# A change to a kernel

A Trainium2 kernel in Tile for eight cores. Each change is traced through the code before it is run; then its result is given, and at the end why.

## The reference

~~~python
import numpy as np
import jax
import jax.numpy as jnp
def _softmax(x, axis=-1):
    return jax.nn.softmax(x, axis=axis)
def _gelu(x):
    return jax.nn.gelu(x, approximate=True)
def _silu(x):
    return jax.nn.silu(x)
def _sigmoid(x):
    return jax.nn.sigmoid(x)
def _layernorm(x, axis=-1, eps=1e-05):
    m = jnp.mean(x, axis=axis, keepdims=True)
    v = jnp.var(x, axis=axis, keepdims=True)
    return (x - m) / jnp.sqrt(v + eps)
def _scatter_add(tgt, idx, src, axis=0):
    return tgt.at[idx].add(src)
def _segment_sum(src, seg, n):
    return jax.ops.segment_sum(src, seg, n)
kernel_name = 'mk_adj_resnorm_d2_adj_r2_fd17ea'
def setup_float32(seed: int=0):
    np.random.seed(seed)
    _w = jnp.asarray
    def _rec_inputs():
        import jax
        import jax.numpy as jnp
        _gk = jax.random.key(0)
        x = -0.000125 + 0.9999 * jax.random.normal(jax.random.fold_in(_gk, 1), (8, 1024, 256), jnp.float32)
        _a = jax.random.bernoulli(jax.random.fold_in(_gk, 2), 0.00390625, (1024, 1024))
        _af = _a.astype(jnp.float32)
        adj = _af
        return (x, adj)
    x, adj = _rec_inputs()
    def _L0_gnn_setup():
        import jax, jax.numpy as jnp
        import numpy as np
        ALPHA = 0.2
        key = jax.random.key(0)
        k0, k1, k2, k3 = jax.random.split(key, 4)
        B, N, C, F = (64, 512, 256, 256)
        x = jax.random.normal(k0, (B, N, C), dtype=jnp.float32)
        W = jax.random.normal(k1, (C, F), dtype=jnp.float32) * (1.414 / np.sqrt(C + F))
        a = jax.random.normal(k2, (2 * F, 1), dtype=jnp.float32) * (1.414 / np.sqrt(2 * F + 1))
        beta = jnp.ones((1,), dtype=jnp.float32)
        mask = (jax.random.uniform(k3, (N, N)) < 0.3).astype(jnp.float32)
        return {'x': x, 'W': W, 'a': a, 'beta': beta, 'mask': mask}
    _L0_gnn_all = _L0_gnn_setup()
    _L0_gnn_in = {k: v for k, v in _L0_gnn_all.items() if k in ('W', 'a', 'beta')}
    del _L0_gnn_all
    def _L1_gnn_setup():
        import jax, jax.numpy as jnp
        import numpy as np
        B, N, F_IN, F_OUT = (16, 1024, 256, 256)
        key = jax.random.key(0)
        k1, k2, k3 = jax.random.split(key, 3)
        x = jax.random.normal(k1, (B, N, F_IN), dtype=jnp.float32)
        adj = jax.random.uniform(k2, (N, N), dtype=jnp.float32)
        bound = np.sqrt(6.0 / F_OUT)
        weight = jax.random.uniform(k3, (F_IN, F_OUT), dtype=jnp.float32, minval=-bound, maxval=bound)
        bias = jnp.zeros((F_OUT,), dtype=jnp.float32)
        return {'x': x, 'adj': adj, 'weight': weight, 'bias': bias}
    _L1_gnn_all = _L1_gnn_setup()
    _L1_gnn_in = {k: v for k, v in _L1_gnn_all.items() if k in ('weight', 'bias')}
    del _L1_gnn_all
    return {'x': x, 'adj': adj, 'L0_gnn_W': _L0_gnn_in['W'], 'L0_gnn_a': _L0_gnn_in['a'], 'L0_gnn_beta': _L0_gnn_in['beta'], 'L1_gnn_weight': _L1_gnn_in['weight'], 'L1_gnn_bias': _L1_gnn_in['bias']}
def reference_float32(x, adj, L0_gnn_W, L0_gnn_a, L0_gnn_beta, L1_gnn_weight, L1_gnn_bias):
    import jax
    import jax.numpy as jnp
    def _L0_gnn_ref(x, W, a, beta, mask):
        import jax, jax.numpy as jnp
        import numpy as np
        ALPHA = 0.2
        F_ = W.shape[1]
        h = jnp.einsum('bnc,cf->bnf', x, W)
        a1, a2 = (a[:F_, 0], a[F_:, 0])
        s1 = jnp.einsum('bnf,f->bn', h, a1)
        s2 = jnp.einsum('bnf,f->bn', h, a2)
        e = jax.nn.leaky_relu(s1[:, :, None] + s2[:, None, :], negative_slope=ALPHA)
        e = e * mask[None, :, :]
        att = jax.nn.softmax(e, axis=2)
        h_prime = jnp.einsum('bij,bjf->bif', att, h)
        return jax.nn.elu(h_prime + beta * h)
    def _L1_gnn_ref(x, adj, weight, bias):
        import jax, jax.numpy as jnp
        import numpy as np
        B, N, F_IN, F_OUT = (16, 1024, 256, 256)
        deg = adj.sum(axis=1)
        deg_inv_sqrt = jnp.where(deg > 0, jax.lax.rsqrt(deg), 0.0)
        norm_adj = adj * deg_inv_sqrt[:, None] * deg_inv_sqrt[None, :]
        support = jnp.einsum('bni,io->bno', x, weight)
        output = jnp.einsum('nm,bmo->bno', norm_adj, support)
        return output + bias
    x = _layernorm(x + _L0_gnn_ref(x, L0_gnn_W, L0_gnn_a, L0_gnn_beta, adj), axis=-1)
    x = _layernorm(x + _L1_gnn_ref(x, adj, L1_gnn_weight, L1_gnn_bias), axis=-1)
    return x
_drawn_inputs = setup_float32
def setup_float32(seed=0):
    import zlib
    import numpy as np
    out = dict(_drawn_inputs(seed))
    spreads = {'L1_gnn_bias': (0.0, 0.1)}
    factors = {'L0_gnn_a': 6.23}
    for name, (base, spread) in spreads.items():
        noise = np.random.default_rng([zlib.crc32(name.encode()), seed]).standard_normal(out[name].shape)
        drawn = base * np.exp(spread * noise) if base else spread * noise
        out[name] = jnp.asarray(drawn.astype(out[name].dtype))
    for name, factor in factors.items():
        out[name] = (out[name] * factor).astype(out[name].dtype)
    return out
def setup_inputs():
    return {k: jnp.asarray(v).astype(jnp.bfloat16) for k, v in setup_float32(0).items()}
def reference(**inputs):
    out = reference_float32(**{k: v.astype(jnp.float32) for k, v in inputs.items()})
    return jax.tree.map(lambda v: v.astype(jnp.bfloat16), out)
~~~

## The kernel

This version passes the check below.

~~~python
import concourse.bass as bass
import concourse.tile as tile
from concourse import libnrt, mybir
F32 = mybir.dt.float32
BF16 = mybir.dt.bfloat16
ACT = mybir.ActivationFunctionType
ALU = mybir.AluOpType
AX = mybir.AxisListType
ALPHA = 0.2
EPS = 1e-5
NB = 2
P = 128
F = 256
IT = 4
JT = 8
def input_shard_spec():
    return {
        "x": (("core_a", "core_b"), None, None),
        "adj": ("hbm", None),
    }
def _core(arm, rank):
    logical = int(arm.logical)
    target = logical - logical % 8 + rank
    phys = libnrt.logical_to_physical_core_id(target, arm.node_id_4)
    pa = libnrt.PhysicalAddress.from_phys(phys, node_id=arm.node_id_4)
    return pa, libnrt.get_dma_mask_from_physical(arm.pa.phys, pa.phys)
def kernel(tc: tile.TileContext, ins: dict, outs: list) -> None:
    nc = tc.nc
    x, adj = ins["x"], ins["adj"]
    out = outs[0]
    pid = nc.sync.partition_id()
    half = pid & 1
    own0 = half * 512
    oth0 = 512 - half * 512
    from contextlib import ExitStack
    with ExitStack() as st:
        const = st.enter_context(tc.tile_pool(name="const", bufs=1))
        data = st.enter_context(tc.tile_pool(name="data", bufs=1))
        work = st.enter_context(tc.tile_pool(name="work", bufs=2))
        small = st.enter_context(tc.tile_pool(name="small", bufs=4))
        ps_tr = st.enter_context(tc.tile_pool(name="ps_tr", bufs=2, space=bass.MemoryType.PSUM))
        ps_big = st.enter_context(tc.tile_pool(name="ps_big", bufs=1, space=bass.MemoryType.PSUM))
        ps_h = st.enter_context(tc.tile_pool(name="ps_h", bufs=1, space=bass.MemoryType.PSUM))
        ps_u = st.enter_context(tc.tile_pool(name="ps_u", bufs=2, space=bass.MemoryType.PSUM))
        xs = [data.tile([P, JT, F], BF16, name=f"xs{b}") for b in range(NB)]
        adjs = data.tile([P, IT, 2, 512], BF16, name="adjs")
        Wx = const.tile([P, 2, 258], BF16, name="Wx")
        W1 = const.tile([P, 2, F], BF16, name="W1")
        a_b = const.tile([P, 2, F], BF16, name="a_b")
        beta_b = const.tile([P, 1], BF16, name="beta_b")
        bias_b = const.tile([P, F], BF16, name="bias_b")
        starts = (own0, oth0)
        nc.scalar.dma_start(out=Wx[:, :, 0:F], in_=ins["L0_gnn_W"].rearrange("(k p) f -> p k f", p=P))
        nc.scalar.dma_start(
            out=a_b[:], in_=ins["L0_gnn_a"].rearrange("(k f) o -> o k f", k=2).broadcast_to([P, 2, F])
        )
        for hh in range(2):
            nc.sync.dma_start(
                out=xs[0][:, hh * 4 : hh * 4 + 4, :],
                in_=x[0, bass.ds(starts[hh], 512), :].rearrange("(p t) c -> p t c", t=4),
            )
        for hh in range(2):
            nc.sync.dma_start(
                out=adjs[:, :, hh, :],
                in_=adj[:, bass.ds(starts[hh], 512)].rearrange("(p t) j -> p t j", t=IT),
            )
        for hh in range(2):
            nc.sync.dma_start(
                out=xs[1][:, hh * 4 : hh * 4 + 4, :],
                in_=x[1, bass.ds(starts[hh], 512), :].rearrange("(p t) c -> p t c", t=4),
            )
        nc.scalar.dma_start(out=W1[:], in_=ins["L1_gnn_weight"].rearrange("(k p) f -> p k f", p=P))
        nc.scalar.dma_start(out=beta_b[:], in_=ins["L0_gnn_beta"].rearrange("(o u) -> o u", o=1).broadcast_to([P, 1]))
        nc.scalar.dma_start(out=bias_b[:], in_=ins["L1_gnn_bias"].rearrange("(o f) -> o f", o=1).broadcast_to([P, F]))
        from concourse.masks import make_identity
        ident = const.tile([P, P], BF16, name="ident")
        make_identity(nc, ident[:])
        ones = const.tile([P, 1], BF16, name="ones")
        nc.gpsimd.memset(ones[:], 1.0)
        mhalf = const.tile([P, IT], F32, name="mhalf")
        nc.gpsimd.memset(mhalf[:], -0.5)
        hx = [data.tile([P, JT, 257], BF16, name=f"hx{b}") for b in range(NB)]
        for b in range(NB):
            nc.gpsimd.memset(hx[b][:, :, 256:257], 1.0)
        wa = const.tile([P, 2, 2], F32, name="wa")
        for k in range(2):
            for u in range(2):
                junk = work.tile([P, F], F32, name="junk")
                nc.vector.tensor_tensor_reduce(
                    out=junk[:], in0=Wx[:, k, 0:F], in1=a_b[:, 1 - u, :], scale=1.0, scalar=0.0,
                    op0=ALU.mult, op1=ALU.add, accum_out=wa[:, k, u : u + 1],
                )
        nc.vector.tensor_copy(Wx[:, :, F : F + 2], wa[:])
        wa2b = const.tile([P, 2, P], BF16, name="wa2b")
        nc.vector.tensor_copy(wa2b[:], wa[:, :, 0:1].broadcast_to([P, 2, P]))
        aT = data.tile([P, JT, IT * P], BF16, name="aT")
        for jp in range(JT // 2):
            pt = ps_tr.tile([P, 2, IT * P], BF16, name="pt")
            for u in range(2):
                jt = jp * 2 + u
                hh, t = divmod(jt, 4)
                for it in range(IT):
                    nc.tensor.transpose(pt[:, u, it * P : (it + 1) * P], adjs[:, it, hh, t::4], ident[:])
            nc.vector.tensor_copy(aT[:, 2 * jp : 2 * jp + 2, :], pt[:])
        pd = ps_u.tile([P, 512], F32, name="pu")
        for it in range(IT):
            for jt in range(JT):
                nc.tensor.matmul(
                    pd[:, it : it + 1], lhsT=aT[:, jt, it * P : (it + 1) * P], rhs=ones[:],
                    start=jt == 0, stop=jt == JT - 1,
                )
        dinv = const.tile([P, IT], F32, name="dinv")
        dgt = const.tile([P, IT], F32, name="dgt")
        dcl = const.tile([P, IT], F32, name="dcl")
        nc.vector.tensor_scalar(out=dgt[:], in0=pd[:, 0:IT], scalar1=0.0, scalar2=None, op0=ALU.is_gt)
        nc.vector.tensor_scalar(out=dcl[:], in0=pd[:, 0:IT], scalar1=1e-30, scalar2=None, op0=ALU.max)
        nc.gpsimd.tensor_tensor(out=dcl[:], in0=dcl[:], in1=mhalf[:], op=ALU.pow)
        nc.gpsimd.tensor_tensor(out=dinv[:], in0=dcl[:], in1=dgt[:], op=ALU.mult)
        supp_own = [data.tile([P, IT, F], BF16, name=f"supp_own{b}") for b in range(NB)]
        supp_oth = [data.tile([P, IT, F], BF16, name=f"supp_oth{b}") for b in range(NB)]
        recv = [data.tile([P, 8, IT, F], BF16, name=f"recv{b}") for b in range(NB)]
        x1b = [data.tile([P, IT, F], BF16, name=f"x1b{b}") for b in range(NB)]
        of = [data.tile([P, IT, F], BF16, name=f"of{b}") for b in range(NB)]
        def stats(t4, mv):
            st6 = small.tile([P, IT, 6], F32, name="st6")
            for it in range(IT):
                nc.vector.bn_stats(out=st6[:, it, :], in_=t4[:, it, :])
                nc.vector.bn_aggr(out=mv[:, it, :], in_=st6[:, it, :])
            ve = small.tile([P, IT], F32, name="ve")
            rstd = small.tile([P, IT], F32, name="rstd")
            nc.vector.tensor_scalar(out=ve[:], in0=mv[:, :, 1], scalar1=EPS, scalar2=None, op0=ALU.add)
            nc.gpsimd.tensor_tensor(out=rstd[:], in0=ve[:], in1=mhalf[:], op=ALU.pow)
            return rstd
        def layer0(b):
            xT = work.tile([P, 2, JT * P], BF16, name="xT")
            for k in range(2):
                pt = ps_tr.tile([P, JT, P], BF16, name="pt")
                for jt in range(JT):
                    nc.tensor.transpose(pt[:, jt, :], xs[b][:, jt, k * P : (k + 1) * P], ident[:])
                nc.vector.tensor_copy(xT[:, k, :], pt[:].rearrange("p a b -> p (a b)"))
            s12 = work.tile([P, JT, 2], F32, name="s12")
            for jp in range(JT // 2):
                ph = ps_h.tile([P, 2, 512], F32, name="ph")
                for u in range(2):
                    jt = jp * 2 + u
                    for k in range(2):
                        nc.tensor.matmul(
                            ph[:, u, 0:258], lhsT=xT[:, k, jt * P : (jt + 1) * P], rhs=Wx[:, k, :],
                            start=k == 0, stop=k == 1,
                        )
                nc.scalar.copy(hx[b][:, 2 * jp : 2 * jp + 2, 0:F], ph[:, :, 0:F])
                nc.vector.tensor_copy(s12[:, 2 * jp : 2 * jp + 2, :], ph[:, :, 256:258])
            s2b = ps_big.tile([P, 2, 512], F32, name="s2b")
            for n in range(2):
                for k in range(2):
                    nc.tensor.matmul(
                        s2b[:, n, :], lhsT=wa2b[:, k, :], rhs=xT[:, k, n * 512 : (n + 1) * 512],
                        start=k == 0, stop=k == 1,
                    )
            bh = work.tile([P, IT, F], BF16, name="bh")
            nc.gpsimd.tensor_scalar(
                out=bh[:], in0=hx[b][:, 0:IT, 0:F], scalar1=beta_b[:], scalar2=None, op0=ALU.mult
            )
            PT = work.tile([P, JT, IT * P], BF16, name="PT")
            y4 = work.tile([P, IT, F], BF16, name="y4")
            for it in range(IT):
                z = work.tile([P, JT, P], F32, name="z")
                lr = work.tile([P, JT, P], F32, name="lr")
                nc.scalar.activation(
                    z[:], s2b[:].rearrange("p n (t q) -> p (n t) q", t=4), ACT.Identity, bias=s12[:, it, 1:2]
                )
                nc.vector.scalar_tensor_tensor(
                    out=lr[:], in0=z[:], scalar=ALPHA, in1=z[:], op0=ALU.mult, op1=ALU.max
                )
                e = work.tile([P, JT * P], F32, name="e")
                mx = small.tile([P, 1], F32, name="mx")
                adjv = adjs[:, it, :, :].rearrange("p h (q t) -> p h t q", t=4)
                for hh in range(2):
                    nc.vector.tensor_tensor(
                        out=e[:, hh * 512 : hh * 512 + 512].rearrange("p (t q) -> p t q", t=4),
                        in0=lr[:, hh * 4 : hh * 4 + 4, :], in1=adjv[:, hh], op=ALU.mult,
                    )
                nc.vector.tensor_reduce(out=mx[:], in_=e[:], axis=AX.X, op=ALU.max, negate=True)
                pr = work.tile([P, JT * P], BF16, name="pr")
                nc.scalar.activation(pr[:], e[:], ACT.Exp, bias=mx[:])
                pt = ps_tr.tile([P, JT, P], BF16, name="pt")
                for jt in range(JT):
                    nc.tensor.transpose(pt[:, jt, :], pr[:, jt * P : (jt + 1) * P], ident[:])
                nc.vector.tensor_copy(PT[:, :, it * P : (it + 1) * P], pt[:])
                pu = ps_u.tile([P, 512], F32, name="pu")
                for jt in range(JT):
                    nc.tensor.matmul(
                        pu[:, 0:257], lhsT=PT[:, jt, it * P : (it + 1) * P], rhs=hx[b][:, jt, :],
                        start=jt == 0, stop=jt == JT - 1,
                    )
                rl = small.tile([P, 1], F32, name="rl")
                nc.vector.reciprocal(out=rl[:], in_=pu[:, 256:257])
                nc.vector.scalar_tensor_tensor(
                    out=y4[:, it, :], in0=pu[:, 0:F], scalar=rl[:], in1=bh[:, it, :], op0=ALU.mult, op1=ALU.add
                )
            mn = work.tile([P, IT, F], BF16, name="mn")
            nc.vector.tensor_scalar(out=mn[:], in0=y4[:], scalar1=0.0, scalar2=None, op0=ALU.min)
            ex = work.tile([P, IT, F], BF16, name="ex")
            nc.scalar.activation(ex[:], mn[:], ACT.Exp)
            xr = work.tile([P, IT, F], BF16, name="xr")
            nc.vector.scalar_tensor_tensor(
                out=xr[:], in0=y4[:], scalar=0.0, in1=xs[b][:, 0:IT, :], op0=ALU.max, op1=ALU.add
            )
            t4 = work.tile([P, IT, F], F32, name="t4")
            nc.vector.tensor_tensor(out=t4[:], in0=xr[:], in1=ex[:], op=ALU.add)
            mv = small.tile([P, IT, 2], F32, name="mv")
            rstd = stats(t4, mv)
            x1 = work.tile([P, IT, F], BF16, name="x1")
            for it in range(IT):
                nc.vector.tensor_scalar(
                    out=x1[:, it, :], in0=t4[:, it, :], scalar1=mv[:, it, 0:1], scalar2=rstd[:, it : it + 1],
                    op0=ALU.subtract, op1=ALU.mult,
                )
            for it in range(IT):
                nc.gpsimd.tensor_tensor(out=x1b[b][:, it, :], in0=x1[:, it, :], in1=bias_b[:], op=ALU.add)
            pt = ps_tr.tile([P, 2, IT, P], BF16, name="pt")
            for k in range(2):
                for it in range(IT):
                    nc.tensor.transpose(pt[:, k, it, :], x1[:, it, k * P : (k + 1) * P], ident[:])
            x1T = work.tile([P, 2, IT, P], BF16, name="x1T")
            nc.vector.tensor_copy(x1T[:], pt[:])
            ph = ps_h.tile([P, 4, 256], F32, name="ph")
            for it in range(IT):
                for k in range(2):
                    nc.tensor.matmul(ph[:, it, :], lhsT=x1T[:, k, it, :], rhs=W1[:, k, :], start=k == 0, stop=k == 1)
            for it in range(IT):
                nc.scalar.activation(supp_own[b][:, it, :], ph[:, it, :], ACT.Copy, scale=dinv[:, it : it + 1])
        def layer1(b):
            v4 = work.tile([P, IT, F], F32, name="v4")
            for it in range(IT):
                pu = ps_u.tile([P, 512], F32, name="pu")
                for jt in range(JT):
                    rhs = supp_own[b][:, jt, :] if jt < 4 else supp_oth[b][:, jt - 4, :]
                    nc.tensor.matmul(
                        pu[:, 0:F], lhsT=aT[:, jt, it * P : (it + 1) * P], rhs=rhs, start=jt == 0, stop=jt == JT - 1
                    )
                nc.vector.scalar_tensor_tensor(
                    out=v4[:, it, :], in0=pu[:, 0:F], scalar=dinv[:, it : it + 1], in1=x1b[b][:, it, :],
                    op0=ALU.mult, op1=ALU.add,
                )
            mv = small.tile([P, IT, 2], F32, name="mv")
            rstd = stats(v4, mv)
            for it in range(IT):
                nc.vector.tensor_scalar(
                    out=of[b][:, it, :], in0=v4[:, it, :], scalar1=mv[:, it, 0:1], scalar2=rstd[:, it : it + 1],
                    op0=ALU.subtract, op1=ALU.mult,
                )
        with tc.collective(
            replica_groups=[list(range(8))],
            shared_outs=[*[s[:] for s in supp_oth], *[r[:] for r in recv]],
            sems=2 * NB,
        ) as cc:
            def exchange(b):
                for arm in tc.SwitchCoreId([mybir.EngineType.Pool], n=128):
                    pa, mask = _core(arm, (int(arm.logical) % 8) ^ 1)
                    cc.remote_dma(
                        supp_oth[b][:], supp_own[b][:], remote_sem=cc.sems[b],
                        pid=pa.pnc, routing_id=pa.rid, dma_engine_mask=mask,
                    )
                cc.wait_inc(cc.sems[b], 16, acquire=[supp_oth[b][:]])
            def gather(b):
                for arm in tc.SwitchCoreId([mybir.EngineType.Pool, mybir.EngineType.SP], n=128):
                    rank = int(arm.logical) % 8
                    if rank:
                        pa, mask = _core(arm, 0)
                        cc.remote_dma(
                            recv[b][:, rank], of[b][:], remote_sem=cc.sems[NB + b],
                            pid=pa.pnc, routing_id=pa.rid, dma_engine_mask=mask,
                        )
                    else:
                        total = sum(_core_mask_from(arm, r) for r in range(1, 8))
                        nc.sync.dma_start(out=dst(b, 0), in_=of[b][:])
                        cc.wait_inc(cc.sems[NB + b], total, acquire=[recv[b][:]])
                        for r in range(1, 8):
                            nc.sync.dma_start(out=dst(b, r), in_=recv[b][:, r])
            def dst(b, r):
                rows = out[2 * (r // 2) + b, (r % 2) * 512 : (r % 2) * 512 + 512, :]
                return rows.rearrange("(p t) f -> p t f", t=IT)
            layer0(0)
            exchange(0)
            layer0(1)
            exchange(1)
            layer1(0)
            gather(0)
            layer1(1)
            gather(1)
def _core_mask_from(arm, rank):
    logical = int(arm.logical)
    phys = libnrt.logical_to_physical_core_id(logical - logical % 8 + rank, arm.node_id_4)
    return bin(libnrt.get_dma_mask_from_physical(phys, arm.pa.phys)).count("1")
~~~

## The check

Each version is built for the chip and then run in the instruction-level simulator with its race detector on. The run must end, and the outputs must be finite and agree with the reference within bounds. A version can fail by a data race, a semaphore race, a deadlock, NaN or inf, wrong values, a read of memory that it has not written, or a refusal by the build. The simulator fills memory that was never written with NaN and refuses most reads of bytes that still belong to an earlier tile. Tile gives a tile its slot at its first write; tiles of one tag take their slots in the order in which the code first writes them, while other ready work may be reordered; a deadlock over slots is found when the kernel is built. The race detector takes semaphore waits and drains, with what follows from them, as order. Queue order serves between TensorE's matmuls and transposes, except in the row-tile case below; on another engine it does not order a compute instruction's write after an earlier compute instruction's read, whatever the distance. It also counts as data races, when nothing orders them, two engines on one PSUM bank and 32-partition quadrant, reads included; two matmuls from different row tiles of one tiling mode into one bank and quadrant; and two Pool instructions in which different Q7 cores both read or both write the same 16 partitions, the cores being counted from each operand's start partition. A wait on an engine's compute instruction covers its earlier compute instructions. Most reads of SBUF or PSUM bytes last written under another tensor's name are refused, padding included.

## Change 1, to the kernel above

~~~diff
--- before.py
+++ after.py
@@ -1,87 +1,88 @@
+from contextlib import ExitStack
 import concourse.bass as bass
 import concourse.tile as tile
 from concourse import libnrt, mybir
+from concourse.masks import make_identity
 F32 = mybir.dt.float32
 BF16 = mybir.dt.bfloat16
+F16 = mybir.dt.float16
 ACT = mybir.ActivationFunctionType
 ALU = mybir.AluOpType
-AX = mybir.AxisListType
+ENG = mybir.EngineType
 ALPHA = 0.2
 EPS = 1e-5
 NB = 2
 P = 128
 F = 256
 IT = 4
-JT = 8
+HW = 260
 def input_shard_spec():
-    return {
-        "x": (("core_a", "core_b"), None, None),
-        "adj": ("hbm", None),
-    }
+    return {}
 def _core(arm, rank):
     logical = int(arm.logical)
     target = logical - logical % 8 + rank
     phys = libnrt.logical_to_physical_core_id(target, arm.node_id_4)
     pa = libnrt.PhysicalAddress.from_phys(phys, node_id=arm.node_id_4)
     return pa, libnrt.get_dma_mask_from_physical(arm.pa.phys, pa.phys)
+def _core_mask_from(arm, rank):
+    logical = int(arm.logical)
+    phys = libnrt.logical_to_physical_core_id(logical - logical % 8 + rank, arm.node_id_4)
+    return bin(libnrt.get_dma_mask_from_physical(phys, arm.pa.phys)).count("1")
 def kernel(tc: tile.TileContext, ins: dict, outs: list) -> None:
     nc = tc.nc
     x, adj = ins["x"], ins["adj"]
     out = outs[0]
     pid = nc.sync.partition_id()
     half = pid & 1
+    b0 = pid & 6
     own0 = half * 512
     oth0 = 512 - half * 512
-    from contextlib import ExitStack
     with ExitStack() as st:
         const = st.enter_context(tc.tile_pool(name="const", bufs=1))
         data = st.enter_context(tc.tile_pool(name="data", bufs=1))
         work = st.enter_context(tc.tile_pool(name="work", bufs=2))
         small = st.enter_context(tc.tile_pool(name="small", bufs=4))
         ps_tr = st.enter_context(tc.tile_pool(name="ps_tr", bufs=2, space=bass.MemoryType.PSUM))
-        ps_big = st.enter_context(tc.tile_pool(name="ps_big", bufs=1, space=bass.MemoryType.PSUM))
         ps_h = st.enter_context(tc.tile_pool(name="ps_h", bufs=1, space=bass.MemoryType.PSUM))
-        ps_u = st.enter_context(tc.tile_pool(name="ps_u", bufs=2, space=bass.MemoryType.PSUM))
-        xs = [data.tile([P, JT, F], BF16, name=f"xs{b}") for b in range(NB)]
-        adjs = data.tile([P, IT, 2, 512], BF16, name="adjs")
-        Wx = const.tile([P, 2, 258], BF16, name="Wx")
+        ps_s = st.enter_context(tc.tile_pool(name="ps_s", bufs=1, space=bass.MemoryType.PSUM))
+        ps_u = st.enter_context(tc.tile_pool(name="ps_u", bufs=3, space=bass.MemoryType.PSUM))
+        xs = [data.tile([P, IT, F], BF16, name=f"xs{b}") for b in range(NB)]
+        adjs = [data.tile([P, IT, 512], BF16, name=f"adjs{h}") for h in range(2)]
+        Wx = const.tile([P, 2, 257], BF16, name="Wx")
         W1 = const.tile([P, 2, F], BF16, name="W1")
         a_b = const.tile([P, 2, F], BF16, name="a_b")
         beta_b = const.tile([P, 1], BF16, name="beta_b")
         bias_b = const.tile([P, F], BF16, name="bias_b")
-        starts = (own0, oth0)
         nc.scalar.dma_start(out=Wx[:, :, 0:F], in_=ins["L0_gnn_W"].rearrange("(k p) f -> p k f", p=P))
         nc.scalar.dma_start(
             out=a_b[:], in_=ins["L0_gnn_a"].rearrange("(k f) o -> o k f", k=2).broadcast_to([P, 2, F])
         )
-        for hh in range(2):
+        def load_x(b):
             nc.sync.dma_start(
-                out=xs[0][:, hh * 4 : hh * 4 + 4, :],
-                in_=x[0, bass.ds(starts[hh], 512), :].rearrange("(p t) c -> p t c", t=4),
+                out=xs[b][:],
+                in_=x[bass.ds(b0 + b, 1), bass.ds(own0, 512), :].rearrange("o (p t) c -> p (o t) c", t=IT),
             )
-        for hh in range(2):
+        load_x(0)
+        for hh, start in enumerate((own0, oth0)):
             nc.sync.dma_start(
-                out=adjs[:, :, hh, :],
-                in_=adj[:, bass.ds(starts[hh], 512)].rearrange("(p t) j -> p t j", t=IT),
+                out=adjs[hh][:],
+                in_=adj[bass.ds(own0, 512), bass.ds(start, 512)].rearrange("(p t) j -> p t j", t=IT),
             )
-        for hh in range(2):
-            nc.sync.dma_start(
-                out=xs[1][:, hh * 4 : hh * 4 + 4, :],
-                in_=x[1, bass.ds(starts[hh], 512), :].rearrange("(p t) c -> p t c", t=4),
-            )
+        load_x(1)
         nc.scalar.dma_start(out=W1[:], in_=ins["L1_gnn_weight"].rearrange("(k p) f -> p k f", p=P))
         nc.scalar.dma_start(out=beta_b[:], in_=ins["L0_gnn_beta"].rearrange("(o u) -> o u", o=1).broadcast_to([P, 1]))
         nc.scalar.dma_start(out=bias_b[:], in_=ins["L1_gnn_bias"].rearrange("(o f) -> o f", o=1).broadcast_to([P, F]))
-        from concourse.masks import make_identity
         ident = const.tile([P, P], BF16, name="ident")
         make_identity(nc, ident[:])
         ones = const.tile([P, 1], BF16, name="ones")
         nc.gpsimd.memset(ones[:], 1.0)
         mhalf = const.tile([P, IT], F32, name="mhalf")
         nc.gpsimd.memset(mhalf[:], -0.5)
-        hx = [data.tile([P, JT, 257], BF16, name=f"hx{b}") for b in range(NB)]
+        avg = const.tile([P, P], BF16, name="avg")
+        nc.gpsimd.memset(avg[:], 1.0 / F)
+        hx = [[data.tile([P, IT, HW], BF16, name=f"hx{b}{h}") for h in range(2)] for b in range(NB)]
         for b in range(NB):
-            nc.gpsimd.memset(hx[b][:, :, 256:257], 1.0)
+            nc.gpsimd.memset(hx[b][0][:, :, 256:258], 1.0)
         wa = const.tile([P, 2, 2], F32, name="wa")
         for k in range(2):
             for u in range(2):
@@ -90,206 +91,217 @@
                     out=junk[:], in0=Wx[:, k, 0:F], in1=a_b[:, 1 - u, :], scale=1.0, scalar=0.0,
                     op0=ALU.mult, op1=ALU.add, accum_out=wa[:, k, u : u + 1],
                 )
-        nc.vector.tensor_copy(Wx[:, :, F : F + 2], wa[:])
-        wa2b = const.tile([P, 2, P], BF16, name="wa2b")
-        nc.vector.tensor_copy(wa2b[:], wa[:, :, 0:1].broadcast_to([P, 2, P]))
-        aT = data.tile([P, JT, IT * P], BF16, name="aT")
-        for jp in range(JT // 2):
-            pt = ps_tr.tile([P, 2, IT * P], BF16, name="pt")
-            for u in range(2):
-                jt = jp * 2 + u
-                hh, t = divmod(jt, 4)
-                for it in range(IT):
-                    nc.tensor.transpose(pt[:, u, it * P : (it + 1) * P], adjs[:, it, hh, t::4], ident[:])
-            nc.vector.tensor_copy(aT[:, 2 * jp : 2 * jp + 2, :], pt[:])
-        pd = ps_u.tile([P, 512], F32, name="pu")
-        for it in range(IT):
-            for jt in range(JT):
-                nc.tensor.matmul(
-                    pd[:, it : it + 1], lhsT=aT[:, jt, it * P : (it + 1) * P], rhs=ones[:],
-                    start=jt == 0, stop=jt == JT - 1,
-                )
+        nc.vector.tensor_copy(Wx[:, :, F : F + 1], wa[:, :, 0:1])
+        wa1b = const.tile([P, 2, P], BF16, name="wa1b")
+        nc.vector.tensor_copy(wa1b[:], wa[:, :, 1:2].broadcast_to([P, 2, P]))
+        aT = [data.tile([P, IT, IT * P], BF16, name=f"aT{h}") for h in range(2)]
         dinv = const.tile([P, IT], F32, name="dinv")
-        dgt = const.tile([P, IT], F32, name="dgt")
-        dcl = const.tile([P, IT], F32, name="dcl")
-        nc.vector.tensor_scalar(out=dgt[:], in0=pd[:, 0:IT], scalar1=0.0, scalar2=None, op0=ALU.is_gt)
-        nc.vector.tensor_scalar(out=dcl[:], in0=pd[:, 0:IT], scalar1=1e-30, scalar2=None, op0=ALU.max)
-        nc.gpsimd.tensor_tensor(out=dcl[:], in0=dcl[:], in1=mhalf[:], op=ALU.pow)
-        nc.gpsimd.tensor_tensor(out=dinv[:], in0=dcl[:], in1=dgt[:], op=ALU.mult)
-        supp_own = [data.tile([P, IT, F], BF16, name=f"supp_own{b}") for b in range(NB)]
-        supp_oth = [data.tile([P, IT, F], BF16, name=f"supp_oth{b}") for b in range(NB)]
-        recv = [data.tile([P, 8, IT, F], BF16, name=f"recv{b}") for b in range(NB)]
+        W1c = const.tile([P, 2, F], BF16, name="W1c")
+        def adj_transpose(hh):
+            for tp in range(2):
+                pt = ps_tr.tile([P, 2, IT * P], BF16, name="pt")
+                for u in range(2):
+                    for it in range(IT):
+                        nc.tensor.transpose(
+                            pt[:, u, it * P : (it + 1) * P], adjs[hh][:, it, tp * 2 + u :: 4], ident[:]
+                        )
+                nc.vector.tensor_copy(aT[hh][:, 2 * tp : 2 * tp + 2, :], pt[:])
+        def degrees():
+            pd = ps_u.tile([P, 512], F32, name="pu")
+            for it in range(IT):
+                for jt in range(2 * IT):
+                    nc.tensor.matmul(
+                        pd[:, it : it + 1], lhsT=aT[jt // 4][:, jt % 4, it * P : (it + 1) * P], rhs=ones[:],
+                        start=jt == 0, stop=jt == 2 * IT - 1,
+                    )
+            dgt = const.tile([P, IT], F32, name="dgt")
+            dcl = const.tile([P, IT], F32, name="dcl")
+            nc.vector.tensor_scalar(out=dgt[:], in0=pd[:, 0:IT], scalar1=0.0, scalar2=None, op0=ALU.is_gt)
+            nc.vector.tensor_scalar(out=dcl[:], in0=pd[:, 0:IT], scalar1=1e-30, scalar2=None, op0=ALU.max)
+            nc.gpsimd.tensor_tensor(out=dcl[:], in0=dcl[:], in1=mhalf[:], op=ALU.pow)
+            nc.gpsimd.tensor_tensor(out=dinv[:], in0=dcl[:], in1=dgt[:], op=ALU.mult)
+        def center_w1():
+            pw = ps_u.tile([P, 512], F32, name="pu")
+            for k in range(2):
+                nc.tensor.matmul(pw[:, 0:F], lhsT=avg[:], rhs=W1[:, k, :], start=k == 0, stop=k == 1)
+            for k in range(2):
+                nc.vector.tensor_tensor(out=W1c[:, k, :], in0=W1[:, k, :], in1=pw[:, 0:F], op=ALU.subtract)
+        supp = [[data.tile([P, IT, F], BF16, name=f"supp{b}{h}") for h in range(2)] for b in range(NB)]
+        rv = [[data.tile([P, 8, 2, F], BF16, name=f"rv{b}{q}") for q in range(2)] for b in range(NB)]
         x1b = [data.tile([P, IT, F], BF16, name=f"x1b{b}") for b in range(NB)]
-        of = [data.tile([P, IT, F], BF16, name=f"of{b}") for b in range(NB)]
-        def stats(t4, mv):
+        bh = [data.tile([P, IT, F], BF16, name=f"bh{b}") for b in range(NB)]
+        xT = [data.tile([P, 2, IT * P], BF16, name=f"xT{b}") for b in range(NB)]
+        s1b = [None] * NB
+        def project(b):
+            pt = ps_tr.tile([P, 2, IT, P], BF16, name="pt")
+            for k in range(2):
+                for t in range(IT):
+                    nc.tensor.transpose(pt[:, k, t, :], xs[b][:, t, k * P : (k + 1) * P], ident[:])
+            nc.vector.tensor_copy(xT[b][:], pt[:].rearrange("p k t q -> p k (t q)"))
+            for tp in range(2):
+                ph = ps_h.tile([P, 2, 512], F32, name="ph")
+                for u in range(2):
+                    t = tp * 2 + u
+                    for k in range(2):
+                        nc.tensor.matmul(
+                            ph[:, u, 0:257], lhsT=xT[b][:, k, t * P : (t + 1) * P], rhs=Wx[:, k, :],
+                            start=k == 0, stop=k == 1,
+                        )
+                nc.scalar.copy(hx[b][0][:, 2 * tp : 2 * tp + 2, 0:F], ph[:, :, 0:F])
+                nc.vector.tensor_copy(hx[b][0][:, 2 * tp : 2 * tp + 2, 258:260].bitcast(F32), ph[:, :, 256:257])
+            s1b[b] = ps_s.tile([P, IT * P], F32, name="s1b")
+            for k in range(2):
+                nc.tensor.matmul(s1b[b][:], lhsT=wa1b[:, k, :], rhs=xT[b][:, k, :], start=k == 0, stop=k == 1)
+            nc.vector.tensor_scalar(
+                out=bh[b][:], in0=hx[b][0][:, :, 0:F], scalar1=beta_b[:], scalar2=1.0, op0=ALU.mult, op1=ALU.add
+            )
+        def attend(b):
+            PT = work.tile([P, 2 * IT, IT * P], BF16, name="PT")
+            y4 = work.tile([P, IT, F], BF16, name="y4")
+            for g in range(4):
+                hh, tp = divmod(g, 2)
+                z = work.tile([P, 2, IT * P], F16, name="z")
+                for u in range(2):
+                    nc.scalar.activation(
+                        z[:, u, :], s1b[b][:], ACT.Identity,
+                        bias=hx[b][hh][:, 2 * tp + u, 258:260].bitcast(F32),
+                    )
+                w = work.tile([P, 2, IT * P], F16, name="w")
+                nc.vector.tensor_scalar(out=w[:], in0=z[:], scalar1=ALPHA, scalar2=None, op0=ALU.mult)
+                nc.vector.tensor_tensor(out=z[:], in0=z[:], in1=w[:], op=ALU.max)
+                nc.vector.tensor_tensor(out=w[:], in0=z[:], in1=aT[hh][:, 2 * tp : 2 * tp + 2, :], op=ALU.mult)
+                nc.scalar.activation(PT[:, 2 * g : 2 * g + 2, :], w[:], ACT.Exp)
+            mn = work.tile([P, IT, F], BF16, name="mn")
+            t4 = work.tile([P, IT, F], BF16, name="t4")
             st6 = small.tile([P, IT, 6], F32, name="st6")
+            mv = small.tile([P, IT, 2], F32, name="mv")
+            for ip in range(2):
+                for it in (2 * ip, 2 * ip + 1):
+                    pu = ps_u.tile([P, 512], F32, name="pu")
+                    for jt in range(2 * IT):
+                        nc.tensor.matmul(
+                            pu[:, 0:257], lhsT=PT[:, jt, it * P : (it + 1) * P], rhs=hx[b][jt // 4][:, jt % 4, 0:257],
+                            start=jt == 0, stop=jt == 2 * IT - 1,
+                        )
+                    rl = small.tile([P, 1], F32, name="rl")
+                    nc.vector.reciprocal(out=rl[:], in_=pu[:, 256:257])
+                    nc.vector.scalar_tensor_tensor(
+                        out=y4[:, it, :], in0=pu[:, 0:F], scalar=rl[:], in1=bh[b][:, it, :], op0=ALU.mult, op1=ALU.add
+                    )
+                s = slice(2 * ip, 2 * ip + 2)
+                nc.vector.tensor_scalar(
+                    out=mn[:, s, :], in0=y4[:, s, :], scalar1=1.0, scalar2=0.0, op0=ALU.subtract, op1=ALU.min
+                )
+                nc.scalar.activation(mn[:, s, :], mn[:, s, :], ACT.Exp)
+                nc.vector.tensor_tensor(out=y4[:, s, :], in0=y4[:, s, :], in1=mn[:, s, :], op=ALU.max)
+                nc.vector.tensor_tensor(out=t4[:, s, :], in0=y4[:, s, :], in1=xs[b][:, s, :], op=ALU.add)
+            pt = ps_tr.tile([P, 2, IT, P], BF16, name="pt")
+            for it in range(IT):
+                for k in range(2):
+                    nc.tensor.transpose(pt[:, k, it, :], t4[:, it, k * P : (k + 1) * P], ident[:])
+            tT = work.tile([P, 2, IT, P], BF16, name="tT")
+            nc.vector.tensor_copy(tT[:], pt[:])
             for it in range(IT):
                 nc.vector.bn_stats(out=st6[:, it, :], in_=t4[:, it, :])
                 nc.vector.bn_aggr(out=mv[:, it, :], in_=st6[:, it, :])
             ve = small.tile([P, IT], F32, name="ve")
             rstd = small.tile([P, IT], F32, name="rstd")
+            dr = small.tile([P, IT], F32, name="dr")
             nc.vector.tensor_scalar(out=ve[:], in0=mv[:, :, 1], scalar1=EPS, scalar2=None, op0=ALU.add)
             nc.gpsimd.tensor_tensor(out=rstd[:], in0=ve[:], in1=mhalf[:], op=ALU.pow)
-            return rstd
-        def layer0(b):
-            xT = work.tile([P, 2, JT * P], BF16, name="xT")
-            for k in range(2):
-                pt = ps_tr.tile([P, JT, P], BF16, name="pt")
-                for jt in range(JT):
-                    nc.tensor.transpose(pt[:, jt, :], xs[b][:, jt, k * P : (k + 1) * P], ident[:])
-                nc.vector.tensor_copy(xT[:, k, :], pt[:].rearrange("p a b -> p (a b)"))
-            s12 = work.tile([P, JT, 2], F32, name="s12")
-            for jp in range(JT // 2):
+            nc.vector.tensor_tensor(out=dr[:], in0=rstd[:], in1=dinv[:], op=ALU.mult)
+            for tp in range(2):
                 ph = ps_h.tile([P, 2, 512], F32, name="ph")
                 for u in range(2):
-                    jt = jp * 2 + u
+                    it = 2 * tp + u
                     for k in range(2):
                         nc.tensor.matmul(
-                            ph[:, u, 0:258], lhsT=xT[:, k, jt * P : (jt + 1) * P], rhs=Wx[:, k, :],
-                            start=k == 0, stop=k == 1,
-                        )
-                nc.scalar.copy(hx[b][:, 2 * jp : 2 * jp + 2, 0:F], ph[:, :, 0:F])
-                nc.vector.tensor_copy(s12[:, 2 * jp : 2 * jp + 2, :], ph[:, :, 256:258])
-            s2b = ps_big.tile([P, 2, 512], F32, name="s2b")
-            for n in range(2):
-                for k in range(2):
+                            ph[:, u, 0:F], lhsT=tT[:, k, it, :], rhs=W1c[:, k, :], start=k == 0, stop=k == 1
+                        )
+                for u in range(2):
+                    it = 2 * tp + u
+                    nc.scalar.activation(supp[b][0][:, it, :], ph[:, u, 0:F], ACT.Copy, scale=dr[:, it : it + 1])
+            for it in range(IT):
+                nc.vector.scalar_tensor_tensor(
+                    out=x1b[b][:, it, :], in0=t4[:, it, :], scalar=rstd[:, it : it + 1], in1=bias_b[:],
+                    op0=ALU.mult, op1=ALU.add,
+                )
+        def aggregate(b, q):
+            v = work.tile([P, 2, F], BF16, name="v")
+            st6 = small.tile([P, 2, 6], F32, name="st6b")
+            mv = small.tile([P, 2, 2], F32, name="mvb")
+            for u in range(2):
+                it = 2 * q + u
+                pu = ps_u.tile([P, 512], F32, name="pu")
+                for jt in range(2 * IT):
                     nc.tensor.matmul(
-                        s2b[:, n, :], lhsT=wa2b[:, k, :], rhs=xT[:, k, n * 512 : (n + 1) * 512],
-                        start=k == 0, stop=k == 1,
-                    )
-            bh = work.tile([P, IT, F], BF16, name="bh")
-            nc.gpsimd.tensor_scalar(
-                out=bh[:], in0=hx[b][:, 0:IT, 0:F], scalar1=beta_b[:], scalar2=None, op0=ALU.mult
-            )
-            PT = work.tile([P, JT, IT * P], BF16, name="PT")
-            y4 = work.tile([P, IT, F], BF16, name="y4")
-            for it in range(IT):
-                z = work.tile([P, JT, P], F32, name="z")
-                lr = work.tile([P, JT, P], F32, name="lr")
-                nc.scalar.activation(
-                    z[:], s2b[:].rearrange("p n (t q) -> p (n t) q", t=4), ACT.Identity, bias=s12[:, it, 1:2]
-                )
+                        pu[:, 0:F], lhsT=aT[jt // 4][:, jt % 4, it * P : (it + 1) * P], rhs=supp[b][jt // 4][:, jt % 4, :],
+                        start=jt == 0, stop=jt == 2 * IT - 1,
+                    )
                 nc.vector.scalar_tensor_tensor(
-                    out=lr[:], in0=z[:], scalar=ALPHA, in1=z[:], op0=ALU.mult, op1=ALU.max
-                )
-                e = work.tile([P, JT * P], F32, name="e")
-                mx = small.tile([P, 1], F32, name="mx")
-                adjv = adjs[:, it, :, :].rearrange("p h (q t) -> p h t q", t=4)
-                for hh in range(2):
-                    nc.vector.tensor_tensor(
-                        out=e[:, hh * 512 : hh * 512 + 512].rearrange("p (t q) -> p t q", t=4),
-                        in0=lr[:, hh * 4 : hh * 4 + 4, :], in1=adjv[:, hh], op=ALU.mult,
-                    )
-                nc.vector.tensor_reduce(out=mx[:], in_=e[:], axis=AX.X, op=ALU.max, negate=True)
-                pr = work.tile([P, JT * P], BF16, name="pr")
-                nc.scalar.activation(pr[:], e[:], ACT.Exp, bias=mx[:])
-                pt = ps_tr.tile([P, JT, P], BF16, name="pt")
-                for jt in range(JT):
-                    nc.tensor.transpose(pt[:, jt, :], pr[:, jt * P : (jt + 1) * P], ident[:])
-                nc.vector.tensor_copy(PT[:, :, it * P : (it + 1) * P], pt[:])
-                pu = ps_u.tile([P, 512], F32, name="pu")
-                for jt in range(JT):
-                    nc.tensor.matmul(
-                        pu[:, 0:257], lhsT=PT[:, jt, it * P : (it + 1) * P], rhs=hx[b][:, jt, :],
-                        start=jt == 0, stop=jt == JT - 1,
-                    )
-                rl = small.tile([P, 1], F32, name="rl")
-                nc.vector.reciprocal(out=rl[:], in_=pu[:, 256:257])
-                nc.vector.scalar_tensor_tensor(
-                    out=y4[:, it, :], in0=pu[:, 0:F], scalar=rl[:], in1=bh[:, it, :], op0=ALU.mult, op1=ALU.add
-                )
-            mn = work.tile([P, IT, F], BF16, name="mn")
-            nc.vector.tensor_scalar(out=mn[:], in0=y4[:], scalar1=0.0, scalar2=None, op0=ALU.min)
-            ex = work.tile([P, IT, F], BF16, name="ex")
-            nc.scalar.activation(ex[:], mn[:], ACT.Exp)
-            xr = work.tile([P, IT, F], BF16, name="xr")
-            nc.vector.scalar_tensor_tensor(
-                out=xr[:], in0=y4[:], scalar=0.0, in1=xs[b][:, 0:IT, :], op0=ALU.max, op1=ALU.add
-            )
-            t4 = work.tile([P, IT, F], F32, name="t4")
-            nc.vector.tensor_tensor(out=t4[:], in0=xr[:], in1=ex[:], op=ALU.add)
-            mv = small.tile([P, IT, 2], F32, name="mv")
-            rstd = stats(t4, mv)
-            x1 = work.tile([P, IT, F], BF16, name="x1")
-            for it in range(IT):
+                    out=v[:, u, :], in0=pu[:, 0:F], scalar=dinv[:, it : it + 1], in1=x1b[b][:, it, :],
+                    op0=ALU.mult, op1=ALU.add,
+                )
+                nc.vector.bn_stats(out=st6[:, u, :], in_=v[:, u, :])
+                nc.vector.bn_aggr(out=mv[:, u, :], in_=st6[:, u, :])
+            ve = small.tile([P, 2], F32, name="veb")
+            rstd = small.tile([P, 2], F32, name="rstdb")
+            nc.vector.tensor_scalar(out=ve[:], in0=mv[:, :, 1], scalar1=EPS, scalar2=None, op0=ALU.add)
+            nc.gpsimd.tensor_tensor(out=rstd[:], in0=ve[:], in1=mhalf[:, 0:2], op=ALU.pow)
+            for u in range(2):
                 nc.vector.tensor_scalar(
-                    out=x1[:, it, :], in0=t4[:, it, :], scalar1=mv[:, it, 0:1], scalar2=rstd[:, it : it + 1],
-                    op0=ALU.subtract, op1=ALU.mult,
-                )
-            for it in range(IT):
-                nc.gpsimd.tensor_tensor(out=x1b[b][:, it, :], in0=x1[:, it, :], in1=bias_b[:], op=ALU.add)
-            pt = ps_tr.tile([P, 2, IT, P], BF16, name="pt")
-            for k in range(2):
-                for it in range(IT):
-                    nc.tensor.transpose(pt[:, k, it, :], x1[:, it, k * P : (k + 1) * P], ident[:])
-            x1T = work.tile([P, 2, IT, P], BF16, name="x1T")
-            nc.vector.tensor_copy(x1T[:], pt[:])
-            ph = ps_h.tile([P, 4, 256], F32, name="ph")
-            for it in range(IT):
-                for k in range(2):
-                    nc.tensor.matmul(ph[:, it, :], lhsT=x1T[:, k, it, :], rhs=W1[:, k, :], start=k == 0, stop=k == 1)
-            for it in range(IT):
-                nc.scalar.activation(supp_own[b][:, it, :], ph[:, it, :], ACT.Copy, scale=dinv[:, it : it + 1])
-        def layer1(b):
-            v4 = work.tile([P, IT, F], F32, name="v4")
-            for it in range(IT):
-                pu = ps_u.tile([P, 512], F32, name="pu")
-                for jt in range(JT):
-                    rhs = supp_own[b][:, jt, :] if jt < 4 else supp_oth[b][:, jt - 4, :]
-                    nc.tensor.matmul(
-                        pu[:, 0:F], lhsT=aT[:, jt, it * P : (it + 1) * P], rhs=rhs, start=jt == 0, stop=jt == JT - 1
-                    )
-                nc.vector.scalar_tensor_tensor(
-                    out=v4[:, it, :], in0=pu[:, 0:F], scalar=dinv[:, it : it + 1], in1=x1b[b][:, it, :],
-                    op0=ALU.mult, op1=ALU.add,
-                )
-            mv = small.tile([P, IT, 2], F32, name="mv")
-            rstd = stats(v4, mv)
-            for it in range(IT):
-                nc.vector.tensor_scalar(
-                    out=of[b][:, it, :], in0=v4[:, it, :], scalar1=mv[:, it, 0:1], scalar2=rstd[:, it : it + 1],
+                    out=rv[b][q][:, 0, u, :], in0=v[:, u, :], scalar1=mv[:, u, 0:1], scalar2=rstd[:, u : u + 1],
                     op0=ALU.subtract, op1=ALU.mult,
                 )
         with tc.collective(
             replica_groups=[list(range(8))],
-            shared_outs=[*[s[:] for s in supp_oth], *[r[:] for r in recv]],
-            sems=2 * NB,
+            shared_outs=[
+                *[hx[b][1][:] for b in range(NB)], *[supp[b][1][:] for b in range(NB)],
+                *[rv[b][q][:, 1:] for b in range(NB) for q in range(2)],
+            ],
+            sems=4 * NB,
         ) as cc:
-            def exchange(b):
-                for arm in tc.SwitchCoreId([mybir.EngineType.Pool], n=128):
+            def swap(pair, sem):
+                for arm in tc.SwitchCoreId([ENG.Pool], n=128):
                     pa, mask = _core(arm, (int(arm.logical) % 8) ^ 1)
                     cc.remote_dma(
-                        supp_oth[b][:], supp_own[b][:], remote_sem=cc.sems[b],
+                        pair[1][:], pair[0][:], remote_sem=sem,
                         pid=pa.pnc, routing_id=pa.rid, dma_engine_mask=mask,
                     )
-                cc.wait_inc(cc.sems[b], 16, acquire=[supp_oth[b][:]])
-            def gather(b):
-                for arm in tc.SwitchCoreId([mybir.EngineType.Pool, mybir.EngineType.SP], n=128):
+                cc.wait_inc(sem, 16, acquire=[pair[1][:]])
+            def gather(b, q):
+                piece, sem = rv[b][q], cc.sems[2 * NB + 2 * b + q]
+                for arm in tc.SwitchCoreId([ENG.Pool, ENG.SP], n=128):
                     rank = int(arm.logical) % 8
                     if rank:
                         pa, mask = _core(arm, 0)
                         cc.remote_dma(
-                            recv[b][:, rank], of[b][:], remote_sem=cc.sems[NB + b],
+                            piece[:, rank], piece[:, 0], remote_sem=sem,
                             pid=pa.pnc, routing_id=pa.rid, dma_engine_mask=mask,
                         )
                     else:
                         total = sum(_core_mask_from(arm, r) for r in range(1, 8))
-                        nc.sync.dma_start(out=dst(b, 0), in_=of[b][:])
-                        cc.wait_inc(cc.sems[NB + b], total, acquire=[recv[b][:]])
-                        for r in range(1, 8):
-                            nc.sync.dma_start(out=dst(b, r), in_=recv[b][:, r])
-            def dst(b, r):
-                rows = out[2 * (r // 2) + b, (r % 2) * 512 : (r % 2) * 512 + 512, :]
-                return rows.rearrange("(p t) f -> p t f", t=IT)
-            layer0(0)
-            exchange(0)
-            layer0(1)
-            exchange(1)
-            layer1(0)
-            gather(0)
-            layer1(1)
-            gather(1)
-def _core_mask_from(arm, rank):
-    logical = int(arm.logical)
-    phys = libnrt.logical_to_physical_core_id(logical - logical % 8 + rank, arm.node_id_4)
-    return bin(libnrt.get_dma_mask_from_physical(phys, arm.pa.phys)).count("1")
+                        cc.wait_inc(sem, total, acquire=[piece[:, 1:]])
+                        for h in range(2):
+                            nc.sync.dma_start(
+                                out=out.rearrange("(g n) (h p t) f -> n h p g (t f)", n=NB, h=2, p=P)[
+                                    b, h, :, :, 2 * q * F : 2 * q * F + 2 * F
+                                ],
+                                in_=piece[:].rearrange("p (g h) t f -> h p g (t f)", h=2)[h],
+                            )
+            project(0)
+            swap(hx[0], cc.sems[0])
+            adj_transpose(0)
+            adj_transpose(1)
+            degrees()
+            center_w1()
+            project(1)
+            swap(hx[1], cc.sems[1])
+            attend(0)
+            swap(supp[0], cc.sems[2])
+            attend(1)
+            swap(supp[1], cc.sems[3])
+            for b in range(NB):
+                for q in range(2):
+                    aggregate(b, q)
+                    gather(b, q)
~~~

### Trace

1. Hunks in order.
   - Header: `HW = 260`, `F16`, and an empty shard spec.
   - Indexing: `b0 = pid & 6`.
   - PSUM pools: `ps_big` goes, `ps_s` (1 buffer) arrives, `ps_u` goes to 3.
   - Loads: `xs[b]` holds own rows only, and `adjs` splits into two tiles.
   - `hx[b][h]` has 260 columns, with 256:258 memset in the own half.
   - `Wx` now has one extra column instead of two, and `wa1b` replaces `wa2b`.
   - New helpers `adj_transpose`, `degrees`, `center_w1`, `project`, `attend` and `aggregate`.
   - Exchange: `swap` moves hx and supp. `rv[b][q]` replaces `recv` and `of`. There are 8 semaphores.

2. Loads. For pid 5, `b0` = 4, `half` = 1 and `own0` = 512, so `xs[0]` holds batch 4, rows 512..1023, with row 512+4p+t on partition p. For pid 7 the last index is 6+1 = 7, inside 8. `adj[bass.ds(own0, 512), bass.ds(start, 512)]` takes own rows, with own columns and then the other columns. In `"o (p t) c -> p (o t) c"` the dimension `o` has size 1, so the merge keeps stride 256. All three indices stay in bounds.

3. PSUM space. `pt` is 2·512 bf16 = 2 KiB, one bank, times 2. `ph` is 4 KiB, two banks. `s1b` is one bank. `pu` is one bank times 3. The sum is 2+2+1+3 = 8 banks, exactly full. SBUF is far from its limit: `rv` is 4·8 KiB and the work pool about 45 KiB.

4. Is there a slot cycle over `s1b`, with one buffer? `project(0)` writes s1b[0]. `project(1)` writes s1b[1] before the code reaches `attend(0)`, the reader of s1b[0].
   - The s1b[1] matmuls must await the eight `nc.scalar.activation(z[:, u, :], s1b[b][:], ...)` of `attend(0)`.
   - Those need hx[0][0], hx[0][1] (from `swap(hx[0])`), z slots and, for z recycling, `w`, `aT` and `PT`. None depends on s1b[1].
   - `swap(hx[1])` reads hx[1][0], filled by the `ph` copies that precede s1b[1], so it does not depend on it either.
   - Tags `pt`, `ph` and `pu` take their project(1)-side uses earlier, and none of those uses sits behind s1b[1].

   Work that is ready may pass, so an acyclic schedule exists: ACT reads s1b[0], then PE writes s1b[1]. The intervening switch arm is on Pool only. Whether it confines other engines' scheduling is not printed. The dependency graph itself has no cycle.

5. Are all bytes of hx written before the swap? Columns 0:256 come from `nc.scalar.copy`, 256:258 from the memset and 258:260 from `tensor_copy(... .bitcast(F32), ph[:, :, 256:257])`. For tp=0 and tp=1 the copies cover t = 0..3. The byte offset is 516 and the row is 520 bytes, both multiples of 4, so the fp32 start is aligned, as the Trainium skill's SBUF page requires. The transfer is whole-tile, so hx[b][1] is full on the peer, under its own name.

6. Can the packed fp32 bits look like NaN? The low half of an fp32, read as bf16, has an all-ones exponent in about 1 of 256 values, and one core sends 512 per batch. Only the bf16-typed remote copy touches those columns under that dtype. Matmuls read 0:257, `bh` reads 0:F, and the bias reads them as F32. A copy preserves bits, so no arithmetic sees a NaN. Whether a copy is screened for finiteness is not printed. This remains a risk.

7. Attention algebra. `wa[:, k, 0]` uses `a_b[:, 1]` (a2), so column 256 is s2. `wa1b` uses a1. z[q, u, i] = s1_i + s2_j, with j = 4q+2tp+u. `aT[hh][:, tp*2+u]` holds adj[4p+it, 4q+t] at column it·128+p, which is the same order as `xT` and `s1b`. For g=0, hh=0 and tp=0; for g=3, hh=1, tp=1 and PT rows 6,7. The jt→hx map `jt // 4, jt % 4` agrees.

8. Does dropping the row maximum overflow? h has deviation about 1 and a about 0.39, so s1 and s2 are about 6 each, z about 9 and the extreme near 45. exp(45) is about 3e19, finite in bf16 and fp32. fp16 holds z, with rounding error about 0.016 at 32 and above. Masked entries give exp(0) = 1, as the reference does. The denominators are positive. Finite, and close.

9. ELU. `bh` = beta·h+1, so y4 = y+1. `mn` = exp(min(y,0)), and the max of y+1 and `mn` is elu(y)+1. The extra 1 shifts the whole row and layer norm removes it.

10. Centring. `avg` = 1/256 in bf16 is exact, and `pw` is the column mean over both k, so t4 @ W1c = (t4−mean) @ W1. `dr` = rstd·dinv supplies the scale. `x1b` leaves out the mean, a row constant that the second layer norm removes. bf16 t4 and v cost about 0.4 percent per value, which the bf16 output comparison should tolerate.

11. Operand legality. `center_w1` has one PSUM input. `beta_b` is a bf16 pointer scalar beside an immediate, and the Trainium skill's page on Vector scalar operands allows any dtype for a pointer scalar. Pool instructions touch only SBUF. Every operand starts at partition 0, so quadrants match.

12. Ordering. In `attend`, `w` is read by the max and then overwritten. The overwriting instruction reads z, which the max wrote, so the wait on that producer also covers its read of `w`. In `mn`, the Exp is in place between Vector steps, each with a true dependence. ACT and Vector both read the `ph` banks in `project`, in one tile, where same-bank accesses of two engines are serialised.

13. Semaphores. Swaps use sems 0..3, and gathers use 4+2b+q, so 4..7. Each has one `wait_inc` and is used once. The swap wait of 16 keeps the partner and mask of the passing code. The gather total sums the seven senders' mask counts, one remote DMA each, and a partial set cannot reach it.

14. Can the gather wait block peers? Rank 0 waits on (0,0). Peers reach that send after `swap(supp[0])`, whose rank 0 send comes earlier. Even if `swap(supp[1])` came later, aggregate(0,0) needs supp[0] only. No ring of waits forms.

15. Output. `piece[:, 0]` is written by Vector for u=0,1, and 1..7 arrive before the wait ends. For h=1, g=3 the slot is 7, the destination batch is 6+b, the rows are 512+4p+t, and columns 2qF..2qF+2F cover t = 2q, 2q+1. q=0 and q=1 fill all four t. On the SBUF side partition stays in dim 0. Elsewhere rv[:, 1:] is never read.

16. Weighing. The riskiest new access is the bf16-typed swap of packed fp32 bits; its consumer line `bias=hx[b][hh][:, 2 * tp + u, 258:260].bitcast(F32)` reads them under the right dtype. Next is the single `s1b` buffer, whose graph is acyclic. No certain fault was found, so a pass is forecast, with steps 6 and 4 as the residual risks.

Verdict before the run: it passes the check (chance of passing: 66 in 100).

### Result

The version produced NaN or inf.

~~~text
concourse.bass_interp.WorkerFailure: Worker process crashed during simulation: 1 (exit code 1), 2 (exit code 1), 5 (exit code 1)
Worker 1 raised bass_rust.NonfiniteError: hx00_149 has 4 nan elements, 0.0030048076923076925%
(The other workers' errors are in this exception's `raised`, and on stderr.)
~~~

## Trying a fix

Step 6's risk is the fault: hx00's 4 nan elements among 128·4·260 = 133120 are 0.0030048 percent, fp32 halves that the bf16 send of swap(hx[0]) likely reads. Columns 258:260 need finite bf16 values: a rounded s2 and its remainder, summed in fp32.

~~~diff
--- before.py
+++ after.py
@@ -149,5 +149,9 @@
                         )
                 nc.scalar.copy(hx[b][0][:, 2 * tp : 2 * tp + 2, 0:F], ph[:, :, 0:F])
-                nc.vector.tensor_copy(hx[b][0][:, 2 * tp : 2 * tp + 2, 258:260].bitcast(F32), ph[:, :, 256:257])
+                nc.vector.tensor_copy(hx[b][0][:, 2 * tp : 2 * tp + 2, 258:259], ph[:, :, 256:257])
+                nc.vector.tensor_tensor(
+                    out=hx[b][0][:, 2 * tp : 2 * tp + 2, 259:260], in0=ph[:, :, 256:257],
+                    in1=hx[b][0][:, 2 * tp : 2 * tp + 2, 258:259], op=ALU.subtract,
+                )
             s1b[b] = ps_s.tile([P, IT * P], F32, name="s1b")
             for k in range(2):
@@ -161,9 +165,14 @@
             for g in range(4):
                 hh, tp = divmod(g, 2)
+                s2f = small.tile([P, 2, 1], F32, name="s2f")
+                nc.vector.tensor_tensor(
+                    out=s2f[:], in0=hx[b][hh][:, 2 * tp : 2 * tp + 2, 258:259],
+                    in1=hx[b][hh][:, 2 * tp : 2 * tp + 2, 259:260], op=ALU.add,
+                )
                 z = work.tile([P, 2, IT * P], F16, name="z")
                 for u in range(2):
                     nc.scalar.activation(
                         z[:, u, :], s1b[b][:], ACT.Identity,
-                        bias=hx[b][hh][:, 2 * tp + u, 258:260].bitcast(F32),
+                        bias=s2f[:, u, :],
                     )
                 w = work.tile([P, 2, IT * P], F16, name="w")
~~~

Every hx column now holds an ordinary finite bf16 number, so the whole-tile send reads no NaN pattern. The rounded s2 plus its remainder keeps about 16 significant bits, finer than the fp16 z that follows. The subtraction has one PSUM input; s2f adds four tiny SBUF buffers and no PSUM. The sums wait only for hx and free slots, so no slot cycle appears. A later race or the accuracy of bf16 t4 could still be hidden. Chance of passing: 79 in 100.

The patched version passed the check.

The run confirms that with bf16 numbers in columns 258:260 the version passes; it was not run on a chip. The patch changes the stored values, so that the check has nothing left to report. It mends nothing that a chip would meet, because a copy without a cast keeps the fp32 bits whole, so it only quiets the check. It gives up exact fp32 scores for both halves, since `attend` also rebuilds the own rows from rounded score and remainder, and it adds small Vector steps. No other place packs fp32 bits into a bf16 tile.

## Why change 1 failed

The check lists NaN or inf as a failure without limiting it to outputs or to arithmetic, and the run shows it applied to an intermediate tile by its declared BF16. Before the change the scores lay in `s12`, an F32 tile that was never sent, so no bf16 access met their bits. On a chip (not run) the values would be right, and only the checker objects.

The trace in hindsight. Step 6 had the mechanism and the odds, then closed with "A copy preserves bits, so no arithmetic sees a NaN. Whether a copy is screened for finiteness is not printed." It kept this as a risk but did not settle it, although `hx` is declared BF16 and sent whole. Its own figures give 512/256 = 2 expected patterns per tile, over eight cores and two batches, so a bad pattern somewhere was nearly certain. Step 16 named the swap the riskiest access but answered it with the right dtype of the bias line, which says nothing of the send itself, and forecast a pass.

Step 4 says that tag `pu` has a use on the project(1) side, but `project` allocates none; its conclusion about `s1b` stands, and the patched version keeps that single buffer. Step 14 speaks of rank 0 waiting, yet `cc.wait_inc` by default holds no engine; later accesses of `piece[:, 1:]` wait.

To carry over. When a change packs fp32 bits into columns of a bf16 tile, find every read made under the bf16 dtype, copies and remote sends included, and multiply the packed values by about 1/256 to estimate how many a finiteness check will meet.
